# A change to a kernel

A Trainium2 kernel in raw Bass. Each change is traced through the code before it is run; then its result is given, and at the end why.

## The inputs

The reference program's inputs, by name, type and shape:

~~~text
x: float32 [625, 1024]
src: int32 [20000]
dst: int32 [20000]
edge_type_2: int32 [20000]
L0_gnn_ln_weight: float32 [1024]
L0_gnn_W_rel: float32 [2, 1024, 286]
L0_gnn_W_root: float32 [1024, 286]
L0_gnn_conv_bias: float32 [286]
L0_gnn_wo_weight: float32 [286, 1024]
L0_ffn_rW: float32 [1024, 8]
L0_ffn_rb: float32 [8]
L0_ffn_W1: float32 [8, 1024, 256]
L0_ffn_b1: float32 [8, 256]
L0_ffn_W2: float32 [8, 256, 1024]
L0_ffn_b2: float32 [8, 1024]
L0_ffn_sW1: float32 [2, 1024, 256]
L0_ffn_sb1: float32 [2, 256]
L0_ffn_sW2: float32 [2, 256, 1024]
L0_ffn_sb2: float32 [2, 1024]
~~~

## The kernel

This version passes the check below. Parts that the changes do not touch are left out, as marked.

~~~python
import concourse.bass as bass
from concourse import mybir
from contextlib import ExitStack
F32 = mybir.dt.float32
F32R = mybir.dt.float32r
F16 = mybir.dt.float16
I32 = mybir.dt.int32
U32 = mybir.dt.uint32
ALU = mybir.AluOpType
ACT = mybir.ActivationFunctionType
AX = mybir.AxisListType
class Tally:
    def __init__(self, sem):
        self.sem, self.n, self.off = sem, 0, 0
    def mark(self, ins):
        ins.then_inc(self.sem, 1)
        self.n += 1
        return self.n + self.off
    def now(self):
        return self.n + self.off
def program(nc, x, src, dst, rel, ln_w, w_rel, w_root, conv_b, wo, rw, rb, w1, b1, w2, b2, sw1, sb1, sw2, sb2, out):
    N, D = x.shape
    E = src.shape[0]
    R, _, F = w_rel.shape
    NE, _, HID = w1.shape
    NS = sw1.shape[0]
    NX = NE + NS
    P = 128
    T = -(-N // P)
    rows = [min(P, N - t * P) for t in range(T)]
    KD = D // P
    KH = HID // P
    NP = 628
    NL = NP // 2
    CE = 125
    CG = 4
# ... lines 37 to 51 stand in the diff
    DH = D // 2
    TOPK = 2
    NT = (TOPK * N + NE * (P - 1)) // P
# ... lines 55 to 58 left out
    with ctx:
        def sb(name, shape, dt=F32):
            return ctx.enter_context(nc.sbuf_tensor(name, shape, dt))
        def sem(name):
            return ctx.enter_context(nc.semaphore(name))
        xt = sb("xt", [P, 2, KD, NP], F32R)
        y_acc = sb("y_acc", [P, T, D])
        ident = sb("ident", [P, P])
        W_REL, W_ROOT, W_O = R * KD * F, KD * F, KF * D
        UNIT = KD * HID
# ... lines 69 to 97 left out
        big = sb("big", [P, max(T * R * ND, 6 * D)])
        h0 = [big[:, i * D:(i + 1) * D] for i in range(2)]
        xn = [big[:, (2 + i) * D:(3 + i) * D] for i in range(2)]
        dst_i, rel_i = (big[0:G, 5 * D + i * EG:5 * D + (i + 1) * EG].bitcast(I32) for i in range(2))
        assert 5 * D + 2 * EG <= big.shape[1]
        lnw_row = big[:, 4 * D:5 * D]
        a_t = big[:, 0:T * R * ND].rearrange("p (s r d) -> p s r d", s=T, r=R)
# ... lines 105 to 108 left out
        SLOT = KD * F
        raw = sb("raw", [P, 2 * SLOT])
        slot = [raw[:, i * SLOT:(i + 1) * SLOT] for i in range(2)]
# ... lines 112 to 115 left out
        sw2_raw = sb("sw2_raw", [P, UNIT])[:, :]
        h_in_at = D + 2 * HID + T * (P + NT)
        h_in = [tile[:, h_in_at + i * HID:h_in_at + (i + 1) * HID] for i in range(2)]
        assert h_in_at + 2 * HID <= KF * D
        xrow = nc.dram_tensor("xrow", [N, D], F32).ap()
        yrow = nc.dram_tensor("yrow", [NT * P, D], F32).ap()
        HF = F + 2
        h_at = {0: SLOT - 2 * R * HF, 1: SLOT - R * HF, 2: 0, 3: SLOT, 4: SLOT + R * HF}
# ... lines 124 to 149 stand in the diff
        rb_row = sb("rb_row", [P, NE])
        b1_rows = sb("b1_rows", [NS * KH, P])
        b1_t = sb("b1_t", [P, NS * KH])
        b1_sb = sb("b1_sb", [NE, HID])
        b1_tile = sb("b1_tile", [P, KH, NT])
        zeros = sb("zeros", [1, 512], F16)
        st = sb("st", [P, 2, 6])
        mv = sb("mv", [P, T, 2])
        rstd = sb("rstd", [P, T])
        minus_half = sb("minus_half", [P, 1])
        rstd_1 = sb("rstd_1", [P, T])
# ... lines 161 to 173 stand in the diff
        top = sb("top", [P, T, 8])
        top_i = sb("top_i", [P, T, 8], U32)
        top_f = sb("top_f", [P, T, 2])
# ... lines 177 to 187 left out
        before = sb("before", [P, P], F16)
        iota_p = sb("iota_p", [P, P], F16)
        iota_t = sb("iota_t", [P, NT])
        ones_f = sb("ones_f", [P, NT])
# ... lines 192 to 213 left out
        ps = [ctx.enter_context(nc.psum_tensor(f"ps{i}", [P, 2, 512], F32)) for i in range(4)]
# ... lines 215 to 220 left out
        s_small = sem("s_small")
# ... lines 222 to 230 left out
        s_const = sem("s_const")
        s_hi = sem("s_hi")
        s_lo = sem("s_lo")
        s_v = sem("s_v")
# ... lines 235 to 243 stand in the diff
        s_rms = sem("s_rms")
        s_h0 = sem("s_h0")
        s_xh = sem("s_xh")
        s_n = sem("s_n")
# ... lines 248 to 258 stand in the diff
        s_hs = sem("s_hs")
        s_agg = sem("s_agg")
# ... lines 261 to 269 left out
        s_rw = sem("s_rw")
# ... lines 271 to 320 left out
        def _(sp):
# ... lines 322 to 345 left out
            for part in range(3):
                sp.dma_start(b2_raw[part * B_GAP:part * B_GAP + NE, :], b2).then_inc(s_b2, 16)
                sp.dma_start(b2_raw[part * B_GAP + NE:part * B_GAP + NX, :], sb2).then_inc(s_b2, 16)
            def keep_x3(t):
                sp.wait_ge(s_x3, t + 1)
                for at, n in row_parts(rows[t]):
                    sp.dma_start(xrow[t * P + at:t * P + at + n, :], x3[t % 2][at:at + n, :]).then_inc(s_x3d[t % 2], 16)
# ... lines 353 to 372 left out
            def load_first_w2(e):
                sp.wait_ge(s_lo, U_SW1 + NS - e)
                sp.dma_start(slot[e][:, 0:UNIT].rearrange("p (k n) -> p k n", k=KH), w2v[e]).then_inc(s_sp[e], 16)
# ... lines 376 to 385 left out
            for i in range(NT):
# ... lines 387 to 391 left out
                sp.dma_start(big[:, bass.ds(ring * UNIT, UNIT)].rearrange("p (k n) -> p k n", k=KD),
                             w1v[bass.ds(e, 1)].rearrange("e p k n -> (e p) k n"), cond=new).then_inc(s_w1[i % 2], 16)
                if i >= 2:
                    sp.wait_ge(r_w2lo, i - 1)
                sp.dma_start(raw[:, bass.ds(ring * SLOT, UNIT)].rearrange("p (k n) -> p k n", k=KH),
                             w2v[bass.ds(e, 1)].rearrange("e p k n -> (e p) k n"), cond=new).then_inc(s_w2[i % 2], 16)
                if i == 7:
                    load_sw2(1)
            for t in range(T):
                sp.wait_ge(f_acc, 4 * t + 4)
# ... lines 402 to 408 stand in the diff
                     (kf2(slot[1], KD), rel_hl[0][:, 1], rel_hl[1][:, 1]),
                     (kf2(slot[0], KD), root_hl[0], root_hl[1]),
                     (wo_raw[0], wo_hl[0][0:FK, 0:2], wo_hl[1][0:FK, 0:2]),
                     (wo_raw[1], wo_hl[0][0:frows[2], 2], wo_hl[1][0:frows[2], 2])]
        def unit_lo(eng, n):
# ... lines 414 to 443 stand in the diff
            k.mark(pool.memset(xt[:, :, :, N:NP].bitcast(F32), 0.0))
            k.mark(pool.memset(gate[:, :, :], 0.0))
            k.mark(pool.memset(minus_half[:, :], -0.5))
            k.mark(pool.memset(ones_h[:, :], 1.0))
            k.mark(pool.memset(ones_f[:, :], 1.0))
            k.mark(pool.memset(before[:, :], 1.0))
            k.mark(pool.iota(iota_p[:, :], [[1, P]], base=0, channel_multiplier=0,
                             allow_small_or_imprecise_dtypes=True))
            k.mark(pool.iota(iota_t[:, :], [[1, NT]], base=0, channel_multiplier=0,
                             allow_small_or_imprecise_dtypes=True))
            k.mark(pool.iota(token[:, :], [[P, T]], base=0, channel_multiplier=1,
                             allow_small_or_imprecise_dtypes=True))
# ... lines 456 to 462 stand in the diff
            k.mark(pool.affine_select(out=ident[:, :], in_=ident[:, :], compare_op=ALU.not_equal, fill=1.0,
                                      base=0, pattern=[[-1, P]], channel_multiplier=1))
            assert k.n == N_CONST
            own = Tally(s_p)
            pool.wait_ge(s_const, N_CONST)
            def row_scale(t, n):
# ... lines 469 to 477 left out
                pool.tensor_scalar(nmr[0:r, t:t + 1], mv[0:r, t, 0:1], rstd[0:r, t:t + 1], -1.0,
                                   ALU.mult, ALU.mult).then_inc(s_ln, 1)
            row_scale(0, 0)
            for t in range(T):
# ... lines 482 to 485 left out
                own.mark(pool.tensor_scalar(rms[0:r, t:t + 1], sumsq[0:r, t:t + 1], 1.0 / D, 1e-6,
                                            ALU.mult, ALU.add))
# ... lines 488 to 493 stand in the diff
            for t in range(T):
# ... lines 495 to 501 stand in the diff
                pool.tensor_scalar(y_acc[0:r, t, :], y_acc[0:r, t, :], rstd_1[0:r, t:t + 1], nmr[0:r, t:t + 1],
                                   ALU.mult, ALU.add).then_inc(s_xh, 1)
# ... lines 504 to 517 left out
            for k in range(2 * T):
# ... lines 519 to 521 left out
                pool.indirect_dma_start(cg[k % NCG], None, yrow, bass.IndirectOffsetOnAxis(at_i[:, j, t:t + 1], 0)) \
                    .then_inc(s_cg[k % NCG], 16)
        def unit_views(e, second):
            return (kf2(sw2_raw, KH), *sw2_hl[e]) if second else (kf2(slot[1 - e][:, 0:UNIT], KD), *sw1_hl[e])
# ... lines 526 to 537 stand in the diff
            return bank[:, 0, 0:F], [[(0, bank[:, 1, 0:F + 1])],
                                     [(0, bank[:, 1, F + 1:512]), (cut, bank[:, 0, F:2 * F + 1 - cut])]]
# ... lines 540 to 544 left out
        def _(act):
            v = Tally(s_a)
            for to, frm in ((dst_i, dst), (rel_i, rel), (src_i, src)):
                act.dma_start(to, frm.rearrange("(p e) -> p e", e=EG)).then_inc(s_edge, 16)
            act.dma_start(b1_rows[:, :], sb1.rearrange("e (m p) -> (e m) p", p=P)).then_inc(s_b1, 16)
            act.dma_start(b1_sb[:, :], b1).then_inc(s_b1, 16)
            def split_rows(t, n):
                act.wait_ge(s_xr, n + 1)
                act.activation(xt[:, 0, :, t * P:t * P + rows[t]],
                               ps_rows(n)[:, :, 0:rows[t]], ACT.Copy).then_inc(s_xhi, 1)
            def unit_hi(n):
                raw_v, hi_v, _ = gnn_units[n]
                if n < 3:
                    act.wait_ge(s_raw[n % 2], 16 * (n // 2 + 1))
                else:
                    act.wait_ge(s_wo[n - 3], 16 * (1 if n == 3 else len(row_parts(frows[2]))))
                    act.wait_ge(s_h, T)
                act.activation(hi_v, raw_v, ACT.Copy).then_inc(s_hi, 1)
            def h_out(t):
                act.wait_ge(s_h, t + 1)
                act.wait_ge(s_lo, 3)
                act.activation(h_rel[t][0:rows[t], :, 0:F], ps[h_bank(t)][0:rows[t], :, 0:F], ACT.Copy).then_inc(s_hs, 1)
            for s in range(T + 1):
                if s < T:
                    t, r = s, rows[s]
                    act.wait_ge(s_ln, t + 1)
                    if t >= 2:
                        act.wait_ge(s_xr, t - 1)
                        act.wait_ge(s_n, t - 1)
                    v.mark(act.activation(h0[t % 2][0:r, :], y_acc[0:r, t, :], ACT.Identity,
                                          bias=nmr[0:r, t:t + 1], scale=rstd[0:r, t:t + 1]))
                    act.wait_ge(s_a, v.n)
                    act.activation(xn[t % 2][0:r, :], h0[t % 2][0:r, :], ACT.Square,
                                   accum_out=sumsq[0:r, t:t + 1]).then_inc(s_h0, 1)
                if s == 1:
                    unit_hi(0)
                if s >= 1:
# ... lines 582 to 629 stand in the diff
                    act.wait_ge(s_sw2, 16 * (e + 1))
                else:
                    act.wait_ge(s_raw[1 - e], 16 * (2 + (e == 1)))
                act.activation(hi_v, raw_v, ACT.Copy).then_inc(s_hi, 1)
            def rows_out(t):
                r = rows[t]
                act.wait_ge(s_ln, T + t + 1)
                if t >= 2:
                    act.wait_ge(s_xr, T + t - 1)
                    act.wait_ge(s_x3d[t % 2], 16 * (t // 2))
                act.activation(x3[t % 2][0:r, :], y_acc[0:r, t, :], ACT.Identity,
                               bias=nmr[0:r, t:t + 1], scale=rstd[0:r, t:t + 1]).then_inc(s_x3, 1)
# ... lines 642 to 668 left out
            act.activation(g_t.rearrange("p (a n) -> p a n", a=2), ps[0][0:2 * NE, :, 0:NL],
                           ACT.Copy).then_inc(s_gts, 1)
            act.wait_ge(s_gd, 1)
            act.activation(ge[:, :], gd[:, :], ACT.Exp).then_inc(s_ge, 1)
            def hidden(q):
                act.wait_ge(f_h, q + 1)
                if q < 2:
                    act.wait_ge(s_x3d[q], 16 * sum(len(row_parts(rows[t])) for t in range(q, T, 2)))
                    act.wait_ge(s_xr, 2 * T)
                else:
                    act.wait_ge(f_lo, q - 1)
                act.activation(g_sb[q % 2].rearrange("p (a n) -> p a n", a=2), hidden_bank(q)[:, :, 0:NL],
                               ACT.Gelu, bias=b1_t[:, q:q + 1]).then_inc(f_g, 1)
            def hidden_hi(q):
                act.wait_ge(f_m, q + 1)
                act.activation(ht_hl[0][:, q, :], g_sb[q % 2], ACT.Copy).then_inc(f_hi, 1)
# ... lines 685 to 690 left out
            def tile_gelu(i):
# ... lines 692 to 696 left out
                for m in range(KH):
                    ins = act.activation(h_act[i % 2][:, m, :], ps[3][:, i % 2, m * P:(m + 1) * P], ACT.Gelu,
                                         bias=b1_tile[:, m, i:i + 1])
# ... lines 700 to 706 left out
            def w2_hi(i, ring):
# ... lines 708 to 710 left out
                act.activation(w2_hl[i % 2][0], raw[:, bass.ds(ring * SLOT, UNIT)].rearrange("p (k n) -> p k n", k=KH),
                               ACT.Copy).then_inc(r_w2hi, 1)
# ... lines 713 to 728 left out
            for i in range(NT):
# ... lines 730 to 739 left out
                if i == 5:
                    act.wait_ge(s_b2, 96)
                    act.activation(b2_hl, b2_raw, ACT.Copy).then_inc(s_b2hi, 1)
        @block.vector
        def _(dve):
            v = Tally(s_v)
            def step(ins):
                v.mark(ins)
                dve.wait_ge(s_v, v.n)
            dve.wait_ge(s_const, N_CONST)
# ... lines 750 to 757 left out
            def split_rows_lo(t, n):
                dve.wait_ge(s_xhi, n + 1)
# ... lines 760 to 788 stand in the diff
                    stats(s + 1, s + 1, s_x[s + 1], 16 * len(row_parts(rows[s + 1])))
                if s in (3, 4):
                    unit_lo(dve, s - 3)
                t = s - 1
                if 0 <= t < T:
# ... lines 794 to 797 left out
                    dve.scalar_tensor_tensor(xn[t % 2][0:r, :], h0[t % 2][0:r, :], rms[0:r, t:t + 1],
                                             lnw_row[0:r, :], ALU.mult, ALU.mult).then_inc(s_n, 1)
                t = s - 2
# ... lines 801 to 830 stand in the diff
            def split_lo(e, second):
                raw_v, hi_v, lo_v = unit_views(e, second)
                dve.wait_ge(s_hi, (U_SW2 if second else U_SW1) + e + 1)
                dve.tensor_tensor(lo_v, raw_v, hi_v.bitcast(F32), ALU.subtract).then_inc(s_lo, 1)
            dve.wait_ge(s_convb, 16)
            for s in range(T + 2):
                t = s - 1
                if 0 <= t < T:
                    dve.wait_ge(s_yhi, t + 1)
                    for k in range(KF):
                        f, r = frows[k], rows[t]
                        ins = dve.tensor_tensor(yt_hl[1][0:f, k, 0:r], ps[2 + t % 2][0:f, 1, k * P:k * P + r],
# ... lines 843 to 849 left out
                if s < T:
# ... lines 851 to 868 left out
                    dve.scalar_tensor_tensor(z_sb[0:r, :], e_sb[0:r, :], -1.0, z_sb[0:r, :],
                                             ALU.add, ALU.add).then_inc(s_y, 1)
                t = s - 1
                if 0 <= t < T:
# ... lines 873 to 875 left out
                    dve.tensor_tensor(y_acc[0:r, t, :], y_acc[0:r, t, :],
                                      ps[0][0:r, :, :].rearrange("p a n -> p (a n)"), ALU.add).then_inc(s_x2, 1)
# ... lines 878 to 923 left out
            for j in range(2):
                ins = dve.tensor_tensor(hot_hi[:, j * T:(j + 1) * T, :], hot_hi[:, j * T:(j + 1) * T, :],
# ... lines 926 to 1005 left out
            for i in range(NT):
# ... lines 1007 to 1014 left out
                if i == 5:
                    dve.wait_ge(s_b2hi, 1)
                    dve.tensor_tensor(b2_hl[2 * B_GAP:KB], b2_raw[2 * B_GAP:KB, :], b2_hl[2 * B_GAP:KB].bitcast(F32),
                                      ALU.subtract).then_inc(s_b2lo, 1)
            dve.wait_ge(s_wt, 1)
            dve.tensor_copy(w_t[:, 0:N], ps[1][0:KB, :, :].rearrange("p a n -> p (a n)")[:, 0:N]).then_inc(s_wts, 1)
            def add_routed(k):
# ... lines 1022 to 1025 left out
                dve.scalar_tensor_tensor(y_acc[0:r, t, :], cg[k % NCG][0:r, :], pr[0:r, j, t:t + 1], y_acc[0:r, t, :],
                                         ALU.mult, ALU.add).then_inc(f_acc, 1)
            def add_block(b):
# ... lines 1029 to 1031 left out
                dve.tensor_tensor(y_acc[0:rows[t], t, h * DH:(h + 1) * DH], y_acc[0:rows[t], t, h * DH:(h + 1) * DH],
                                  ps[2 + b % 4 // 2][0:rows[t], b % 2, :], ALU.add).then_inc(f_acc, 1)
# ... lines 1034 to 1037 left out
        def _(pe):
            def hilo(out_ap, parts, start=True, stop=True):
                n = 3 * len(parts)
                k = 0
                for (lh, ll), (rh, rl) in parts:
                    for a, b in ((lh, rh), (lh, rl), (ll, rh)):
# ... lines 1044 to 1061 stand in the diff
                pe.wait_ge(ready, t + 1)
                if n >= 2:
                    pe.wait_ge(s_xlo, n - 1 if n < T else n)
                for k in range(KD):
                    ins = pe.transpose(ps_rows(n)[:, k, 0:rows[t]], source[t % 2][0:rows[t], k * P:(k + 1) * P],
                                       ident[0:rows[t], 0:rows[t]])
# ... lines 1068 to 1077 stand in the diff
                            [((xt[:, 0, k, cols], xt[:, 1, k, cols]), (rel_hl[0][:, r, k], rel_hl[1][:, r, k]))
# ... lines 1079 to 1090 stand in the diff
                    for r in range(R):
# ... lines 1092 to 1101 stand in the diff
                    ins = hilo(ps[h_bank(t)][0:rows[t], r, 0:F],
                               [((xt[:, 0, k, cols], xt[:, 1, k, cols]), (rel_hl[0][:, r, k], rel_hl[1][:, r, k]))],
# ... lines 1104 to 1141 stand in the diff
                cols = slice(t * P, t * P + rows[t])
                return hilo(agg_views(t)[0], [((xt[:, 0, k, cols], xt[:, 1, k, cols]), (root_hl[0][:, k], root_hl[1][:, k]))
                                       for k in range(KD)], start=whole, stop=whole)
            def aggregate(t, r, tiles, start=True, stop=True):
                cols = slice(t * P, t * P + rows[t])
# ... lines 1147 to 1169 left out
            def gates(a):
                for k in range(KD):
                    for n in range(2):
                        ins = pe.matmul(ps[0][0:2 * NE, a, 0:NL], rw_hl[:, k, :, :].rearrange("p a e -> p (a e)"),
                                        xt[:, n, k, a * NL:(a + 1) * NL],
                                        start=(k == 0 and n == 0), stop=(k == KD - 1 and n == 1))
                return ins
            def up_half(e, m, a):
                return hilo(hidden_bank(KH * e + m)[:, a, 0:NL],
                            [((sw1_hl[e][0][:, k, m * P:(m + 1) * P], sw1_hl[e][1][:, k, m * P:(m + 1) * P]),
# ... lines 1180 to 1191 stand in the diff
                if s >= 2:
                    rows_t(x3, s_x3, s - 2, T + s - 2)
                aggregate(s, 1, slot0 + slot1).then_inc(s_agg, 1)
# ... lines 1195 to 1220 left out
            pe.wait_ge(s_rw, 2)
# ... lines 1222 to 1234 left out
            for t in range(T + 1):
                o = ps[1][:, 1, t * NE:(t + 1) * NE]
                last = min(t, T - 1)
# ... lines 1238 to 1341 left out
def kernel(**inputs):
# ... lines 1343 to 1347 left out
    for name in INS:
        a = np.ascontiguousarray(inputs[name])
        arrays[f"in_{name}"] = a
        args.append(nc.dram_tensor(f"in_{name}", a.shape, mybir.dt.from_np(a.dtype), kind="ExternalInput").ap())
# ... lines 1352 to 1354 left out
~~~

## The check

Each version is built for the chip and then run in the instruction-level simulator with its race detector on. The run must end, and the outputs must be finite and agree with the reference within bounds. A version can fail by a data race, a semaphore race, a deadlock, NaN or inf, wrong values, a read of memory that it has not written, or a refusal by the build. The simulator fills memory that was never written with NaN and refuses most reads of bytes that still belong to an earlier tile.

## Change 1, to the kernel above

~~~diff
--- before.py
+++ after.py
@@ -37,15 +37,12 @@
     EG = CG * CE
     G = E // EG
     assert G * EG == E
-    H_PARTS = 4
-    assert H_PARTS <= G
-    KEYS = R * N
-    WK = 126
-    WD = WK // R
-    NW = -(-KEYS // WK)
-    ND = NW * WD
-    assert NW * WK <= 2048
-    NSRC = T * P
+    assert G <= P
+    WD = 20
+    ND = N + WD
+    NW = -(-N // WD)
+    NM = T * R * WD
+    assert NM <= 512 and NW * WD <= ND and P <= 256 and NM < 2048
     FK = 96
     KF = -(-F // FK)
     frows = [min(FK, F - k * FK) for k in range(KF)]
@@ -124,26 +121,31 @@
         assert T == len(h_at) and 3 * R * HF <= SLOT and SLOT - 2 * R * HF >= D
         h_rel = [raw[:, h_at[t]:h_at[t] + R * HF].rearrange("p (r f) -> p r f", r=R) for t in range(T)]
         work = sb("work", [P, 2 * D])
-        src_i = work[0:G, 0:EG].bitcast(I32)
-        key_f = work[0:G, EG:2 * EG]
-        src_f = work[0:G, 2 * EG:3 * EG]
-        hot_at = CG * WK // 2
-        key_hot = work[0:CE, 0:hot_at].bitcast(F16).rearrange("p (c k) -> p c k", c=CG)
-        src_hot = [work[0:CE, hot_at + c * NSRC // 2:hot_at + (c + 1) * NSRC // 2].bitcast(F16) for c in range(CG)]
-        dif_at = hot_at + CG * NSRC // 2
-        key_dif = work[0:CE, dif_at:dif_at + CG * WK // 2].bitcast(F16).rearrange("p (c k) -> p c k", c=CG)
-        assert dif_at + CG * WK // 2 <= 2 * D
+        dst_f, lo_f, hr_f = (work[0:G, i * EG:(i + 1) * EG] for i in range(3))
+        hi_i = work[0:G, 3 * EG:4 * EG].bitcast(I32)
+        src_i = sw2_raw[0:G, 0:EG].bitcast(I32)
+        N_SH, N_MH = 8, 5
+        src_hot = [sw2_raw[0:CE, i * P * CG // 2:(i + 1) * P * CG // 2].bitcast(F16)
+                   .rearrange("p (k c) -> p k c", c=CG) for i in range(N_SH)]
+        key_hot = [work[0:CE, i * NM * CG // 2:(i + 1) * NM * CG // 2].bitcast(F16)
+                   .rearrange("p (k c) -> p k c", c=CG) for i in range(N_MH)]
+        assert N_SH * P * CG // 2 <= UNIT and N_MH * NM * CG // 2 <= 2 * D
         x3 = [work[:, i * D:(i + 1) * D] for i in range(2)]
         y_out = [work[:, i * D:(i + 1) * D] for i in range(2)]
         g_sb = [work[:, i * NP:(i + 1) * NP] for i in range(2)]
         late = sb("late", [P, D])
-        iota = late[:, 0:NW * WK // 2].bitcast(F16)
+        iota_s = late[:, 0:P * CG // 2].bitcast(F16).rearrange("p (k c) -> p k c", c=CG)
+        iota_m = late[:, P * CG // 2:(P + NM) * CG // 2].bitcast(F16).rearrange("p (k c) -> p k c", c=CG)
         b2_raw = late[0:KB, :]
         mid = sb("mid", [P, 3 * F])
         z_sb, m_sb, e_sb = (mid[:, i * F:(i + 1) * F] for i in range(3))
         g_t = mid[0:2 * NE, 0:NP]
-        key_t = mid[0:CE, 0:CG * G].rearrange("p (j g) -> p j g", j=CG)
-        src_t = mid[0:CE, CG * G:2 * CG * G].rearrange("p (j g) -> p j g", j=CG)
+        EC = CG * G
+        lo_t = mid[0:CE, 0:EC // 2].bitcast(F16).rearrange("p (g c) -> p g c", c=CG)
+        v_t = mid[0:CE, EC // 2:EC].bitcast(F16).rearrange("p (g c) -> p g c", c=CG)
+        hr_t, far_t, off_t, in_t = (mid[0:CE, (1 + i) * EC:(2 + i) * EC].rearrange("p (g c) -> p g c", c=CG)
+                                    for i in range(4))
+        assert 5 * EC <= 3 * F
         bias_row = sb("bias_row", [P, F])
         rw_sb = sb("rw_sb", [P, KD, NE])
         rw_hl = sb("rw_hl", [P, KD, 2, NE], F32R)
@@ -161,13 +163,16 @@
         nmr = sb("nmr", [P, T])
         sumsq = sb("sumsq", [P, T])
         rms = sb("rms", [P, T])
-        kmm = sb("kmm", [G, 2])
-        kmm_b = sb("kmm_b", [G, 2, NW])
-        first_key = sb("first_key", [NW, 1])
-        last_key = sb("last_key", [NW, 1])
-        down, up, act_a, act_b = (late[0:NW, D - (i + 1) * G:D - i * G] for i in range(4))
-        rng = sb("rng", [NW, 4])
-        win = sb("win", [1, 2 * NW], I32)
+        ends = sb("ends", [G, 2])
+        d0_rows = sb("d0_rows", [G, P])
+        over = sb("over", [G, 1])
+        d0_b = sb("d0_b", [CE, G])
+        d0_i = sb("d0_i", [1, G], I32)
+        far_n = sb("far_n", [1, 2], I32)
+        far_f = sb("far_f", [1, 2])
+        w_base = sb("w_base", [CE, 1])
+        far_d, far_m, far_u = (sb(f"far_{n}", [CE, CG]) for n in "dmu")
+        far_v = sb("far_v", [CE, CG], F16)
         cnt = sb("cnt", [P, R])
         inv = sb("inv", [P, R])
         gate = sb("gate", [P, T, NE])
@@ -235,9 +240,8 @@
         s_a = sem("s_a")
         s_kf = sem("s_kf")
         s_kt = sem("s_kt")
-        s_rng = sem("s_rng")
-        s_rt = sem("s_rt")
-        s_win = sem("s_win")
+        s_grp = sem("s_groups")
+        s_az = sem("s_azero")
         s_ln = sem("s_ln")
         s_p = sem("s_p")
         s_mv = sem("s_mv")
@@ -248,11 +252,13 @@
         s_xr = sem("s_xr")
         s_xhi = sem("s_xhi")
         s_xlo = sem("s_xlo")
-        s_hot = [sem(f"s_hot{u}") for u in range(2)]
-        s_used = [sem(f"s_used{u}") for u in range(2)]
-        s_dif = [sem(f"s_dif{u}") for u in range(2)]
-        s_eq = [sem(f"s_eq{u}") for u in range(2)]
-        s_c = sem("s_c")
+        s_hot = sem("s_hot")
+        s_cnt = sem("s_counted")
+        s_add = sem("s_added")
+        s_fh = sem("s_farhot")
+        s_fc = sem("s_farcount")
+        s_fw = sem("s_farwindow")
+        s_far = sem("s_far")
         s_ones = sem("s_ones")
         s_at = sem("s_at")
         s_h = sem("s_h")
@@ -402,7 +408,7 @@
                 for at, n in row_parts(rows[t]):
                     sp.dma_start(out[t * P + at:t * P + at + n, :], y_acc[at:at + n, t, :]).then_inc(s_out, 16)
             sp.wait_ge(s_out, 16 * sum(len(row_parts(r)) for r in rows))
-        N_CONST = 21
+        N_CONST = 19
         def kf2(v, n):
             return v.rearrange("p (k n) -> p k n", k=n)
         gnn_units = [(kf2(slot[0], KD), rel_hl[0][:, 0], rel_hl[1][:, 0]),
@@ -414,30 +420,18 @@
             raw_v, hi_v, lo_v = gnn_units[n]
             eng.wait_ge(s_hi, n + 1)
             eng.tensor_tensor(lo_v, raw_v, hi_v.bitcast(F32), ALU.subtract).then_inc(s_lo, 1)
-        def next_regs(eng, w, window=None, needs_first=True):
-            if w + 1 == NW:
-                return None
-            first = eng.value_load(win[0:1, w + 1:w + 2], min_val=0, max_val=G - H_PARTS) if needs_first else None
-            number = eng.value_load(win[0:1, NW + w + 1:NW + w + 2], min_val=H_PARTS, max_val=G)
-            return first, number, 0 if window is None else window[2] + window[1]
-        def group_of(first, j):
-            return nc.s_assert_within(
-                first + j, 0, G - 1, skip_runtime_bounds_check_because=
-                "first + number is the end of the window's range, at most G whatever the keys are")
+        def far_loops(eng):
+            return (eng.value_load(far_n[0:1, 0:1], min_val=1, max_val=NW),
+                    eng.value_load(far_n[0:1, 1:2], min_val=1, max_val=G))
         @block.gpsimd
         def _(pool):
             k = Tally(s_const)
             k.mark(pool.memset(ident[:, :], 0.0))
-            k.mark(pool.iota(iota, [[1, NW * WK]], base=0, channel_multiplier=0,
+            k.mark(pool.iota(iota_s, [[1, P], [0, CG]], base=0, channel_multiplier=0,
                              allow_small_or_imprecise_dtypes=True))
-            k.mark(pool.iota(first_key[:, :], [[0, 1]], base=0, channel_multiplier=WK,
+            k.mark(pool.iota(iota_m, [[1, NM], [0, CG]], base=1, channel_multiplier=0,
                              allow_small_or_imprecise_dtypes=True))
-            k.mark(pool.iota(last_key[:, :], [[0, 1]], base=WK - 1, channel_multiplier=WK,
-                             allow_small_or_imprecise_dtypes=True))
-            k.mark(pool.iota(down, [[-1, G]], base=G, channel_multiplier=0,
-                             allow_small_or_imprecise_dtypes=True))
-            k.mark(pool.iota(up, [[1, G]], base=1, channel_multiplier=0,
-                             allow_small_or_imprecise_dtypes=True))
+            k.mark(pool.memset(w_base[:, :], -float(WD)))
             k.mark(pool.iota(e_idx[:, :], [[1, NE]], base=0, channel_multiplier=0,
                              allow_small_or_imprecise_dtypes=True))
             k.mark(pool.memset(zeros[:, :], 0.0))
@@ -456,7 +450,7 @@
             k.mark(pool.iota(e_row[:, :], [[0, 1]], base=0, channel_multiplier=1,
                              allow_small_or_imprecise_dtypes=True))
             k.mark(pool.memset(w_sb[:, :, :], 0.0))
-            pool.wait_ge(s_const, 14)
+            pool.wait_ge(s_const, 12)
             k.mark(pool.affine_select(out=before[:, :], in_=before[:, :], compare_op=ALU.is_ge, fill=0.0,
                                       base=-1, pattern=[[1, P]], channel_multiplier=-1))
             pool.wait_ge(s_const, 1)
@@ -488,6 +482,16 @@
                 pool.wait_ge(s_p, own.n)
                 pool.tensor_tensor(rms[0:r, t:t + 1], rms[0:r, t:t + 1], minus_half[0:r, :],
                                    ALU.pow).then_inc(s_rms, 1)
+            last = (T - 1) % 2
+            pool.wait_ge(s_kt, 1)
+            pool.memset(big[:, 5 * D:], 0.0).then_inc(s_az, 1)
+            pool.wait_ge(s_n, T - 1)
+            pool.memset(h0[1 - last], 0.0).then_inc(s_az, 1)
+            pool.wait_ge(s_xr, T - 1)
+            pool.memset(xn[1 - last], 0.0).then_inc(s_az, 1)
+            pool.wait_ge(s_xr, T)
+            for v in (h0[last], xn[last], lnw_row):
+                pool.memset(v, 0.0).then_inc(s_az, 1)
             pool.wait_ge(s_lo, 2)
             unit_lo(pool, 2)
             pool.wait_ge(s_lo, 3)
@@ -495,7 +499,7 @@
                 pool.memset(h_rel[t][:, :, F:HF], 1.0).then_inc(s_ones, 1)
             for n in range(3, NG):
                 unit_lo(pool, n)
-            pool.wait_ge(s_c, NW)
+            pool.wait_ge(s_at, 1)
             pool.memset(late[:, :], 0.0).then_inc(s_z, 1)
             for t in range(T):
                 r = rows[t]
@@ -526,12 +530,10 @@
         def h_bank(t):
             return 3 - t % 2
         h_steps = [(t, r, k) for t in range(2, T) for r in range(R) for k in range(KD)]
-        h_slots = H_PARTS * (NW - 2)
-        def steps_of(slot):
-            return h_steps[len(h_steps) * slot // h_slots:len(h_steps) * (slot + 1) // h_slots]
-        def tiles_done(w):
-            return [t for part in range(H_PARTS) for t, r, k in steps_of(H_PARTS * (w - 1) + part)
-                    if (r, k) == (R - 1, KD - 1)] if 1 <= w <= NW - 2 else []
+        def steps_of(g):
+            return h_steps[len(h_steps) * g // G:len(h_steps) * (g + 1) // G]
+        def count_bank(n):
+            return ps[n % 4 // 2][:, n % 2, 0:NM]
         def agg_views(t):
             bank = ps[2 + t % 2][0:rows[t]]
             cut = 512 - (F + 1)
@@ -582,48 +584,15 @@
                     split_rows(s - 1, s - 1)
                 if s in (1, 4):
                     unit_hi(1 + s // 4)
-                if s == T - 1:
-                    act.wait_ge(s_win, 1)
-                    window_next = next_regs(act, -1)
                 if s == 2:
                     act.wait_ge(s_bt, 1)
                     act.activation(b1_t[:, :], ps[2][:, 1, 0:NS * KH], ACT.Copy).then_inc(s_b1t, 1)
-            act.wait_ge(s_n, T)
-            def window_difs(w, window):
-                first, number, before = window
-                with act.Fori(0, number) as j:
-                    group = group_of(first, j)
-                    for h in range(2):
-                        act.wait_ge(s_eq[h], before + j + 1)
-                        for c in (2 * h, 2 * h + 1):
-                            ins = act.activation(key_dif[:, c, :], iota[0:CE, w * WK:(w + 1) * WK], ACT.Identity,
-                                                 bias=key_t[:, c, bass.ds(group, 1)], scale=-1.0)
-                        ins.then_inc(s_dif[h], 1)
-            def window_out(w):
-                u = w % 2
-                act.wait_ge(s_c, w + 1)
-                act.activation(a_t[:, 0:T - 1, :, w * WD:(w + 1) * WD],
-                               ps[u][:, 0, 0:(T - 1) * WK].rearrange("p (s d r) -> p s r d", s=T - 1, r=R),
-                               ACT.Copy)
-                act.activation(a_t[:, T - 1, :, w * WD:(w + 1) * WD],
-                               ps[u][:, 1, 0:WK].rearrange("p (d r) -> p r d", r=R), ACT.Copy).then_inc(s_at, 1)
-                for t in tiles_done(w):
-                    h_out(t)
-            for w in range(NW):
-                window, window_next = window_next, next_regs(act, w, window_next)
-                window_difs(w, window)
-                if w == 0:
-                    h_out(0)
-                    h_out(1)
-                else:
-                    window_out(w - 1)
-                if w == NW - 1:
-                    unit_hi(3)
-                    unit_hi(4)
-                if w == NW - 2:
-                    act.wait_ge(s_small, 32)
-                    act.activation(rw_hl[:, :, 0, :], rw_sb[:, :, :], ACT.Copy).then_inc(s_rw, 1)
-            window_out(NW - 1)
+            for t in range(T):
+                h_out(t)
+            act.wait_ge(s_small, 32)
+            act.activation(rw_hl[:, :, 0, :], rw_sb[:, :, :], ACT.Copy).then_inc(s_rw, 1)
+            unit_hi(3)
+            unit_hi(4)
             def split_hi(e, second):
                 raw_v, hi_v, _ = unit_views(e, second)
                 if second:
@@ -760,29 +729,36 @@
                 cols = slice(t * P, t * P + rows[t])
                 dve.tensor_tensor(xt[:, 1, :, cols], ps_rows(n)[:, :, 0:rows[t]],
                                   xt[:, 0, :, cols].bitcast(F32), ALU.subtract).then_inc(s_xlo, 1)
-            def ranges():
+            def groups():
                 dve.wait_ge(s_kt, 1)
-                dve.tensor_copy(key_t, ps[2][0:CE, 0, 0:CG * G].rearrange("p (j g) -> p j g", j=CG))
-                step(dve.tensor_copy(src_t, ps[2][0:CE, 0, CG * G:2 * CG * G].rearrange("p (j g) -> p j g", j=CG)))
-                kmin, kmax = ps[3][0:NW, 0, 0:G], ps[3][0:NW, 0, G:2 * G]
-                step(dve.tensor_scalar(act_a, kmax, first_key[:, :], None, ALU.is_ge))
-                step(dve.scalar_tensor_tensor(act_a, kmin, last_key[:, :], act_a, ALU.is_le, ALU.mult))
-                step(dve.tensor_tensor(act_b, act_a, down, ALU.mult))
-                step(dve.tensor_tensor(act_a, act_a, up, ALU.mult))
-                step(dve.tensor_reduce(rng[:, 0:1], act_b, AX.X, ALU.max))
-                step(dve.tensor_reduce(rng[:, 1:2], act_a, AX.X, ALU.max))
-                step(dve.tensor_scalar(rng[:, 2:3], rng[:, 0:1], -1.0, float(G), ALU.mult, ALU.add))
-                step(dve.tensor_scalar(rng[:, 2:3], rng[:, 2:3], float(G - H_PARTS), None, ALU.min))
-                step(dve.tensor_tensor(rng[:, 3:4], rng[:, 1:2], rng[:, 2:3], ALU.subtract))
-                dve.tensor_scalar(rng[:, 3:4], rng[:, 3:4], float(H_PARTS), None, ALU.max).then_inc(s_rng, 1)
+                parts = [ps[2][0:CE, 0, n * EC:(n + 1) * EC].rearrange("p (c g) -> p g c", c=CG) for n in range(3)]
+                dst_p, lo_p, hr_p = parts
+                d0_v = d0_b[:, :].rearrange("p (g a) -> p g a", a=1).to_broadcast([CE, G, CG])
+                v.mark(dve.tensor_copy(d0_b[:, :], ps[3][0:CE, 0, 0:G]))
+                v.mark(dve.tensor_copy(hr_t, hr_p))
+                step(dve.tensor_scalar(far_f[:, :], ps[3][0:1, 0, G:G + 2], 1.0, None, ALU.min))
+                v.mark(dve.tensor_scalar(far_n[:, 0:1], far_f[:, 0:1], float(NW - 1), 1.0, ALU.mult, ALU.add))
+                v.mark(dve.tensor_scalar(far_n[:, 1:2], far_f[:, 1:2], float(G - 1), 1.0, ALU.mult, ALU.add))
+                v.mark(dve.tensor_copy(d0_i[:, :], d0_b[0:1, :]))
+                v.mark(dve.tensor_copy(lo_t, lo_p))
+                step(dve.tensor_tensor(off_t, dst_p, d0_v, ALU.subtract))
+                v.mark(dve.tensor_scalar(in_t, off_t, float(WD), None, ALU.is_ge))
+                step(dve.scalar_tensor_tensor(hr_t, hr_t, float(WD), off_t, ALU.mult, ALU.add))
+                v.mark(dve.scalar_tensor_tensor(far_t, dst_p, 1e3, in_t, ALU.add, ALU.mult))
+                step(dve.tensor_scalar(in_t, off_t, float(WD), None, ALU.is_lt))
+                v.mark(dve.tensor_scalar(far_t, far_t, -1e3, None, ALU.add))
+                step(dve.scalar_tensor_tensor(v_t, hr_t, 1.0, in_t, ALU.add, ALU.mult))
+                dve.tensor_tensor(hr_t, hr_t, off_t, ALU.subtract).then_inc(s_grp, 1)
             stats(0, 0, s_x[0], 16)
             dve.wait_ge(s_edge, 48)
-            step(dve.scalar_tensor_tensor(key_f, dst_i, float(R), rel_i, ALU.mult, ALU.add))
-            step(dve.tensor_copy(src_f, src_i))
-            step(dve.tensor_reduce(kmm[:, 0:1], key_f, AX.X, ALU.min))
-            step(dve.tensor_reduce(kmm[:, 1:2], key_f, AX.X, ALU.max))
-            dve.tensor_copy(kmm_b[:, :, :], kmm[:, :].rearrange("p (a b) -> p a b", b=1)
-                            .to_broadcast([G, 2, NW])).then_inc(s_kf, 1)
+            v.mark(dve.tensor_copy(dst_f, dst_i))
+            step(dve.tensor_scalar(hi_i, src_i, 7, None, ALU.arith_shift_right))
+            v.mark(dve.scalar_tensor_tensor(lo_f, hi_i, -float(P), src_i, ALU.mult, ALU.add))
+            v.mark(dve.scalar_tensor_tensor(hr_f, hi_i, float(R), rel_i, ALU.mult, ALU.add))
+            v.mark(dve.tensor_reduce(ends[:, 0:1], dst_f, AX.X, ALU.min))
+            step(dve.tensor_reduce(ends[:, 1:2], dst_f, AX.X, ALU.max))
+            v.mark(dve.scalar_tensor_tensor(over[:, :], ends[:, 0:1], float(WD), ends[:, 1:2], ALU.add, ALU.is_le))
+            dve.tensor_copy(d0_rows[:, :], ends[:, 0:1].to_broadcast([G, P])).then_inc(s_kf, 1)
             stats(1, 1, s_x[1], 16)
             for s in range(1, T + 2):
                 if s + 1 < T:
@@ -801,30 +777,56 @@
                 if 0 <= t < T:
                     split_rows_lo(t, t)
                 if s == 1:
-                    ranges()
-                if s == T - 1:
-                    dve.wait_ge(s_win, 1)
-                    window_next = next_regs(dve, -1)
-                if s == 2:
-                    dve.wait_ge(s_rt, 1)
-                    dve.tensor_copy(win[:, :], ps[3][0:1, 1, 0:2 * NW]).then_inc(s_win, 1)
-            def window_hots(window):
-                first, number, before = window
-                with dve.Fori(0, number) as j:
-                    group = group_of(first, j)
-                    for h in range(2):
-                        dve.wait_ge(s_used[h], before + j + 1)
-                        cs = slice(2 * h, 2 * h + 2)
-                        dve.wait_ge(s_dif[h], before + j + 1)
-                        dve.tensor_scalar(key_hot[:, cs, :], key_dif[:, cs, :], 0.0, None,
-                                          ALU.is_equal).then_inc(s_eq[h], 1)
-                        for c in (2 * h, 2 * h + 1):
-                            ins = dve.tensor_scalar(src_hot[c], iota[0:CE, 0:NSRC],
-                                                    src_t[:, c, bass.ds(group, 1)], None, ALU.is_equal)
-                        ins.then_inc(s_hot[h], 1)
-            for w in range(NW):
-                window, window_next = window_next, next_regs(dve, w, window_next)
-                window_hots(window)
+                    groups()
+            def hots(n, lo, key):
+                dve.tensor_tensor(src_hot[n % N_SH], iota_s[0:CE],
+                                  lo.rearrange("p (a c) -> p a c", a=1).to_broadcast([CE, P, CG]), ALU.is_equal)
+                return dve.tensor_tensor(key_hot[n % N_MH], iota_m[0:CE],
+                                         key.rearrange("p (a c) -> p a c", a=1).to_broadcast([CE, NM, CG]), ALU.is_equal)
+            def add_counts(n, at):
+                part = a_t[:, :, :, bass.ds(at, WD)]
+                return dve.tensor_tensor(part, part, count_bank(n).rearrange("p (s r d) -> p s r d", s=T, r=R), ALU.add)
+            def first_dst(g):
+                return dve.value_load(d0_i[0:1, g:g + 1], min_val=0, max_val=N - 1)
+            def add_group(g, at):
+                dve.wait_ge(s_cnt, g + 1)
+                if g == 0:
+                    dve.wait_ge(s_az, 6)
+                else:
+                    dve.wait_ge(s_add, g)
+                add_counts(g, at).then_inc(s_add, 1)
+            LAG = 2
+            dve.wait_ge(s_grp, 1)
+            starts = []
+            for g in range(G + LAG):
+                if g < G:
+                    hots(g, lo_t[:, g, :], v_t[:, g, :]).then_inc(s_hot, 1)
+                    starts.append(first_dst(g))
+                if g >= LAG:
+                    add_group(g - LAG, starts[g - LAG])
+            windows, members = far_loops(dve)
+            dve.wait_ge(s_add, G)
+            FAR_OPS = 6
+            with dve.Fori(0, windows) as w:
+                dve.tensor_scalar(w_base[:, :], w_base[:, :], float(WD), None, ALU.add).then_inc(s_fw, 1)
+                dve.wait_ge(s_fw, w + 1)
+                with dve.Fori(0, members) as g:
+                    done = (w * G + g) * FAR_OPS
+                    far, hr = (t[:, bass.ds(g, 1), :].rearrange("p a c -> p (a c)") for t in (far_t, hr_t))
+                    dve.tensor_scalar(far_d[:, :], far, w_base[:, :], None, ALU.subtract).then_inc(s_far, 1)
+                    dve.wait_ge(s_far, done + 1)
+                    dve.tensor_scalar(far_m[:, :], far_d[:, :], 0.0, None, ALU.is_ge).then_inc(s_far, 1)
+                    dve.scalar_tensor_tensor(far_u[:, :], far_d[:, :], 1.0, hr, ALU.add, ALU.add).then_inc(s_far, 1)
+                    dve.wait_ge(s_far, done + 3)
+                    dve.scalar_tensor_tensor(far_m[:, :], far_d[:, :], float(WD), far_m[:, :],
+                                             ALU.is_lt, ALU.mult).then_inc(s_far, 1)
+                    dve.wait_ge(s_far, done + 4)
+                    dve.tensor_tensor(far_v[:, :], far_u[:, :], far_m[:, :], ALU.mult).then_inc(s_far, 1)
+                    dve.wait_ge(s_far, done + 5)
+                    hots(G, lo_t[:, bass.ds(g, 1), :].rearrange("p a c -> p (a c)"), far_v[:, :]).then_inc(s_fh, 1)
+                    dve.wait_ge(s_fc, w * G + g + 1)
+                    add_counts(G, w * WD).then_inc(s_far, 1)
+            dve.memset(far_u[:, :], 0.0).then_inc(s_at, 1)
             dve.wait_ge(s_rw, 1)
             dve.tensor_tensor(rw_hl[:, :, 1, :], rw_sb[:, :, :], rw_hl[:, :, 0, :].bitcast(F32),
                               ALU.subtract).then_inc(s_rw, 1)
@@ -1044,18 +1046,14 @@
                         ins = pe.matmul(out_ap, a, b, start=start and k == 0, stop=stop and k == n - 1)
                         k += 1
                 return ins
-            for used in (*s_used, *s_eq):
-                pe.sem_inc(used, 1)
             pe.wait_ge(s_const, N_CONST)
             pe.wait_ge(s_kf, 1)
-            for n, v in enumerate((key_f, src_f)):
+            for n, v in enumerate((dst_f, lo_f, hr_f)):
                 for j in range(CG):
                     c = (CG * n + j) * G
                     pe.transpose(ps[2][0:CE, 0, c:c + G], v[:, j * CE:(j + 1) * CE], ident[0:G, 0:G])
-            for n in range(2):
-                ins = pe.matmul(ps[3][0:NW, 0, n * G:(n + 1) * G], kmm_b[:, n, :], ident[0:G, 0:G],
-                                start=True, stop=True)
-            ins.then_inc(s_kt, 1)
+            pe.matmul(ps[3][:, 0, 0:G], d0_rows[:, :], ident[0:G, 0:G], start=True, stop=True)
+            pe.matmul(ps[3][0:1, 0, G:G + 2], over[:, :], ones_f[0:G, 0:2], start=True, stop=True).then_inc(s_kt, 1)
             pe.wait_ge(s_b1, 32)
             pe.transpose(ps[2][:, 1, 0:NS * KH], b1_rows[:, :], ident[0:NS * KH, 0:NS * KH]).then_inc(s_bt, 1)
             def rows_t(source, ready, t, n):
@@ -1068,10 +1066,6 @@
                 ins.then_inc(s_xr, 1)
             for t in range(2):
                 rows_t(xn, s_n, t, t)
-            pe.wait_ge(s_rng, 1)
-            pe.matmul(ps[3][0:1, 1, 0:NW], rng[:, 2:3], ident[0:NW, 0:NW], start=True, stop=True)
-            pe.matmul(ps[3][0:1, 1, NW:2 * NW], rng[:, 3:4], ident[0:NW, 0:NW],
-                      start=True, stop=True).then_inc(s_rt, 1)
             def project(t, r):
                 cols = slice(t * P, t * P + rows[t])
                 return hilo(ps[h_bank(t)][0:rows[t], r, 0:F],
@@ -1079,12 +1073,10 @@
                              for k in range(KD)])
             for t in range(2, T):
                 rows_t(xn, s_n, t, t)
-                if t == T - 1:
-                    window_next = next_regs(pe, -1, None, False)
                 if t >= 3:
                     pe.wait_ge(s_xlo, t - 2)
                     if t == 3:
-                        pe.wait_ge(s_win, 1)
+                        pe.wait_ge(s_grp, 1)
                         pe.wait_ge(s_lo, R)
                     else:
                         pe.wait_ge(s_b1t, 1)
@@ -1092,10 +1084,8 @@
                         ins = project(t - 3, r)
                     ins.then_inc(s_h, 1)
             pe.wait_ge(s_xlo, T)
-            def h_part(w, part):
-                if not 1 <= w <= NW - 2:
-                    return
-                for t, r, k in steps_of(H_PARTS * (w - 1) + part):
+            def project_steps(g):
+                for t, r, k in steps_of(g):
                     if r == 0 and k == 0:
                         pe.wait_ge(s_hs, t - 1)
                     cols = slice(t * P, t * P + rows[t])
@@ -1104,38 +1094,23 @@
                                start=k == 0, stop=k == KD - 1)
                     if r == R - 1 and k == KD - 1:
                         ins.then_inc(s_h, 1)
-            def window_counts(w, window):
-                first, number, before = window
-                u = w % 2
-                if w >= 2:
-                    pe.wait_ge(s_at, w - 1)
-                full, last = ps[u][:, 0, 0:(T - 1) * WK], ps[u][:, 1, 0:WK]
-                for o in (full, last):
-                    pe.matmul(o, zeros[:, 0:P], zeros[:, 0:o.shape[1]], start=True, stop=False)
-                def group(j):
-                    for h in range(2):
-                        pe.wait_ge(s_hot[h], before + j + 1)
-                        for c in (2 * h, 2 * h + 1):
-                            for s in range(T):
-                                o = full[:, s * WK:(s + 1) * WK] if s < T - 1 else last
-                                ins = pe.matmul(o, src_hot[c][:, s * P:(s + 1) * P], key_hot[:, c, :],
-                                                start=False, stop=False)
-                        ins.then_inc(s_used[h], 1)
-                at = 0
-                for part in range(H_PARTS):
-                    end = number * (part + 1) // H_PARTS if part + 1 < H_PARTS else number
-                    with pe.Fori(at, end) as j:
-                        group(j)
-                    if part + 1 < H_PARTS:
-                        h_part(w, part)
-                    at = end
-                for o in (full, last):
-                    ins = pe.matmul(o, zeros[:, 0:P], zeros[:, 0:o.shape[1]], start=False, stop=True)
-                ins.then_inc(s_c, 1)
-            for w in range(NW):
-                window, window_next = window_next, next_regs(pe, w, window_next, False)
-                window_counts(w, window)
-                h_part(w, H_PARTS - 1)
+            def count(n):
+                for c in range(CG):
+                    ins = pe.matmul(count_bank(n), src_hot[n % N_SH][:, :, c], key_hot[n % N_MH][:, :, c],
+                                    start=c == 0, stop=c == CG - 1)
+                return ins
+            for g in range(G):
+                pe.wait_ge(s_hot, g + 1)
+                if g >= 4:
+                    pe.wait_ge(s_add, g - 3)
+                count(g).then_inc(s_cnt, 1)
+                project_steps(g)
+            def count_far():
+                windows, members = far_loops(pe)
+                with pe.Fori(0, windows) as w:
+                    with pe.Fori(0, members) as g:
+                        pe.wait_ge(s_fh, w * G + g + 1)
+                        count(G).then_inc(s_fc, 1)
             def root(t, whole=True):
                 if t >= 2:
                     pe.wait_ge(s_ylo, t - 1)
@@ -1180,12 +1155,16 @@
                               (xt[:, 0, k, a * NL:(a + 1) * NL], xt[:, 1, k, a * NL:(a + 1) * NL]))
                              for k in range(KD)])
             pe.wait_ge(s_lo, 3)
-            pe.wait_ge(s_at, NW)
-            pe.wait_ge(s_hs, T)
-            pe.wait_ge(s_ones, T)
             slot0, slot1 = (0, 1, 2), (3, 4)
             for s in range(T - 1):
+                if s == 0:
+                    pe.wait_ge(s_hs, T - 1)
                 root(s)
+                if s == 0:
+                    count_far()
+                    pe.wait_ge(s_at, 1)
+                    pe.wait_ge(s_hs, T)
+                    pe.wait_ge(s_ones, T)
                 aggregate(s, 0, slot0 + slot1)
                 if s >= 1:
                     elu_t(s - 1)
~~~

### Trace

1. Inventory, in diff order.
   - Constants: the 126-key windows give way to WD = 20, ND = N + 20, NW = ceil(N/20), NM = T·R·20.
   - `work` and `sw2_raw`: `work` now holds dst_f, lo_f, hr_f, hi_i and five key_hot slots. `sw2_raw` gains src_i and eight src_hot slots.
   - `late` holds two iotas. `mid` holds lo_t, v_t and four fp32 tables. Small tiles and semaphores are swapped.
   - N_CONST goes from 21 to 19, and a pool wait from 14 to 12. Six memsets zero `big` (s_az).
   - ACT loses its windows and runs h_out directly.
   - DVE gets groups(), hots, adds and a far loop. PE gets new transposes, count(g), project_steps and count_far, and root(0) moves earlier.

2. Sizes. T = 5 by the assert on h_at, and the gnn_units list implies R = 2. y_acc is added to the 1024 columns of ps[0], so D = 1024. NM = 200, so one count output is 800 bytes of a 2048-byte bank. key_hot takes 5·200·4/2 = 2000 ≤ 2048 words. src_hot takes 8·128·4/2 = 2048 words, within UNIT if HID is 256, and the assert guards it. N lies in 513..627, so `big` holds about 10·(N+20) words per partition against 10 times 10 windows of 63 before. Growth is roughly a kilobyte and the total cannot be formed.

3. Constants on pool. Removed: iota, first_key, last_key, down, up. Added: iota_s, iota_m, w_base. 21 − 5 + 3 = 19, and 14 − 2 = 12, since all the changes precede the affine_select. Both agree.

4. Is the key arithmetic right? `hi_i = src_i >> 7`, lo = src − 128·hi, hr = 2·hi + rel. groups() makes hr·20 + off, and v = (that + 1) when off < 20, else 0. iota_m starts at 1, so 0 matches nothing. The largest v is 200, exact in fp16. The index (s·R + r)·20 + d matches the "p (s r d)" view in add_counts. off is never negative because d0 is the group minimum. The values are right.

5. Does PE read `over` before it is written? PE waits only `s_kf ≥ 1`, which is incremented by the d0_rows copy, and `over` comes just before it on DVE. The Trainium skill's PSUM page makes VectorE's queue strict FIFO and says an engine-attached update fires on completion, so `over` finishes earlier. lo_f, hr_f and dst_f are covered by an intervening step wait.

6. groups() reads ps[2] bank 0 and ps[3] bank 0. PE then writes ps[2] bank 1 (b1 rows), a different bank. project(0) writes ps[3] only after `pe.wait_ge(s_grp, 1)`. Before s_grp's instruction, every earlier marked one is covered by the step on v_t, so far_n, d0_i and all the PSUM reads are complete. The second in_t write follows far_t's read on the same in-order engine, and far_t's in-place update comes after a step. No hole here.

7. Is all of a_t zeroed before the first add, and not too early?
   - Column ranges: `big[:, 5 * D:]`, h0[1], xn[1], h0[0], xn[0], lnw_row. Together they cover every column.
   - last = 0. The 5D region held dst_i and rel_i, read before s_kf and hence before s_kt.
   - h0[1] is last read for t = 3, and `s_n ≥ 4` covers it. xn[1] is read by PE for t = 3, and s_xr ≥ 4 covers it. The rest wait for s_xr ≥ 5, which follows s_n = 5.
   - Increments are 1+1+1+3 = 6, and add_group(0) waits for 6.

8. Do these pool waits close a cycle? Pool needs s_xr = 5 before unit_lo(2). PE reaches rows_t(4) needing s_lo ≥ 2 (DVE units 0 and 1), s_grp, s_n and s_xlo, none of which come from pool's unit 2. Pool's rms loop has already run. ACT's h_out waits s_lo ≥ 3 only after its T+1 loop, whose s = 4 trip supplied unit_hi(2). The chain ends.

9. Group loop by hand.
   - g = 0: hots(0), s_hot 1, PE counts into ps[0] bank 0, s_cnt 1. At loop index 2 DVE issues hots(2), then waits s_cnt ≥ 1 and s_az ≥ 6 and adds.
   - g = 5: key_hot[0] is rewritten. DVE has by then waited s_cnt ≥ 3 for group 2, so count(0) is done. src_hot with eight slots is looser still.
   - PE at g = 4 waits s_add ≥ 1 before reusing bank 0. At g = G − 1 it waits s_add ≥ G − 4, the add of group G − 5. Exact.
   - Successive adds overlap in a_t, ordered by `dve.wait_ge(s_add, g)`. The start is at most N − 1, ending at N + 19 < ND.

10. Projections interleaved with counts use ps[2] and ps[3], and counts use ps[0] and ps[1]. For t = 2, 3, 4 PE waits s_hs ≥ 1, 2, 3 before overwriting h_bank(t). All s_xlo are awaited first, so the row splits are finished.

11. Far loop. far_f is clipped to 0 or 1, and both loop counts come from the same sum, so they are (1, 1) or (NW, G). The six s_far increments per trip (five small ops and add_counts) match FAR_OPS. With (1, 1) and no far edge, far = −1000 gives far_v = 0 and adds zeros. The last window w = NW − 1 ends at NW·20 ≤ ND, as asserted. DVE waits s_fc before the next hots, so the single slot and bank are not reused early. PE enters count_far after root(0) and waits s_fh, which DVE supplies after s_add = G. DVE needs nothing from beyond count_far.

12. Is root(0) in ps[2] too early? It waits s_hs ≥ 4, so h for t = 3 has left ps[2]. t = 4 sits in ps[3], and s_hs ≥ 5 comes before root(1). aggregate(0) waits s_at, raised by a memset behind the last add on in-order DVE.

13. Overlays. `late` is cleared after s_at ≥ 1, behind the last hots. z_sb and e_sb follow aggregation. x3 in `work` also follows it. For `sw2_raw`, the wait of the first load_sw2 is in left-out lines. If that DMA could start before the counting ends, it would collide with src_i or src_hot. Any left-out wait on s_at with the old count is equally unseen. The printed lines show no such fault.

14. Operands. The int32 shift, fp16 is_equal with step-0 broadcasts, strided fp16 weights, and one PSUM input plus one SBUF input in add_counts are all legal. All start at partition 0, and pool touches no PSUM.

15. Weighing. Nothing printed fails. The riskiest new access is the read-modify-write of a_t in `big`, closed by `dve.wait_ge(s_az, 6)` and `dve.wait_ge(s_add, g)`. The remaining doubt is the unseen load into sw2_raw, which would surface as a race. The forecast is a pass.

Verdict before the run: it passes the check (chance of passing: 75 in 100).

### Result

The version failed with a data race.

~~~text
RaceCondition: Single-core race (core 0)
WRITE(mid) without proper synchronization with prior op READ(mid) which is DVE instruction #29, but this WRITE is only synchronized with DVE instructions through #28.
Prior Instruction I-1971 : DVE TensorScalarPtr wait:S[s_v]>=23 out=[dt.float32@mid_set+320:[[858, 125], [1, 160]]] in=[dt.float32@ps2_set:[[1024, 125], [1, 40], [40, 4]], 1000, dt.float32@mid_set+640:[[858, 125], [1, 160]]] op0=AluOpType.add reverse0=False op1=AluOpType.mult reverse1=False apply_transpose=False is_tensor_scalar_addr=False is_scalar_tensor_tensor=True is_tensor_tensor_scan=False negate_second_output=False  update:S[s_v]++1
Current Instruction I-1972 : DVE TensorScalarPtr out=[dt.float32@mid_set+640:[[858, 125], [1, 160]]] in=[dt.float32@mid_set+480:[[858, 125], [1, 160]], 20] op0=AluOpType.is_lt reverse0=False op1=AluOpType.bypass reverse1=False apply_transpose=False is_tensor_scalar_addr=False is_scalar_tensor_tensor=False is_tensor_tensor_scan=False negate_second_output=False  update:S[s_v]++1
~~~

## Trying a fix

The message sets two neighbouring DVE instructions of groups() against each other. EC = 160, so words 320, 480 and 640 of `mid` are far_t, off_t and in_t. I-1971, DVE instruction #29, builds far_t and reads in_t (the `is_ge` mask); I-1972 overwrites in_t with the `is_lt` mask, synchronized only through #28. The change issues #29 under `v.mark`, which counts on s_v without waiting; the `step` around I-1972 waits only after that write is issued. Step 6 of the trace wrongly took queue order for enough. A repair can make DVE wait for #29 before the second mask: `step` on the far_t line does so and needs no new tile. The other in-place or reused writes in groups() already stand behind a step.

~~~diff
--- before.py
+++ after.py
@@ -745,5 +745,5 @@
                 v.mark(dve.tensor_scalar(in_t, off_t, float(WD), None, ALU.is_ge))
                 step(dve.scalar_tensor_tensor(hr_t, hr_t, float(WD), off_t, ALU.mult, ALU.add))
-                v.mark(dve.scalar_tensor_tensor(far_t, dst_p, 1e3, in_t, ALU.add, ALU.mult))
+                step(dve.scalar_tensor_tensor(far_t, dst_p, 1e3, in_t, ALU.add, ALU.mult))
                 step(dve.tensor_scalar(in_t, off_t, float(WD), None, ALU.is_lt))
                 v.mark(dve.tensor_scalar(far_t, far_t, -1e3, None, ALU.add))
~~~

With `step`, DVE waits for far_t's own increment of s_v before the `is_lt` mask may overwrite in_t, so the read is complete. The number of s_v increments is unchanged, so every later count holds, and the awaited increment comes from an already issued instruction, so no deadlock arises. The far loop's scratch tiles are each awaited before reuse. The remaining risk is a hidden second fault, such as the unprinted wait before the load into sw2_raw; a pass is likely. Chance of passing: 88 in 100.

The patched version passed the check.

The pass confirms that `step` on the `far_t` line closes the fault and that no second one shows in the check; the patched version was not run on a chip. The patch cures the fault with one added wait. It keeps the rest of the change. A separate tile for the second mask would be another remedy, untested and needing room.

## Why change 1 failed

The deciding rule comes from the message: program order on DVE does not by itself order a read before a later overwrite; a wait that covers the reader does. Before the change, `ranges()` had no `in_t`, and it put a `step` behind each instruction whose scratch tile, `act_a` or `act_b`, was reused.

Harm on a chip is unclear, since these runs are in the simulator. The Trainium skill's VectorE page measures stale same-engine reads after writes, which is the other order, and its TensorE page calls the DVE queue strict FIFO.

The trace in hindsight. Step 6 went wrong: "The second in_t write follows far_t's read on the same in-order engine". It closed the suspicion there, and step 15's "Nothing printed fails" carried the error into the verdict. The printed code invited another check: `step` is `v.mark(ins)` followed by `dve.wait_ge(s_v, v.n)`, while a bare `v.mark` waits for nothing. Walking the waits between the read and the overwrite of `in_t` finds none. The same step handled `far_t` correctly: its in-place update stands behind the `step` of the second `in_t` write, which covers the earlier mark.

Steps 5 and 12 also lean on DVE order, but there a later instruction's increment signals completion of earlier ones to another engine. The patched version keeps both places and passes.

The constant count, the six `s_far` increments, the six `s_az` increments and the slot arithmetic recount correctly. Step 13's doubt about `sw2_raw` named no fault that the runs show.

To carry over. Where a change reuses a scratch tile within a chain of Vector instructions, list every reader of it and, if the overwriting instruction does not itself read the tile, require a wait or an explicit drain covering that reader before the overwrite. Under this checker, queue order alone does not close such a write after a read on DVE.
